# A change to a kernel

A Trainium2 kernel in raw Bass. Each change is traced through the code before it is run; then its result is given, and at the end why.

## The inputs

From the reference program:

~~~python
kernel_name = 'mk_adj_resnorm_d2_adj_r2_90cfc2'
~~~

The reference program's inputs, by name, type and shape:

~~~text
x: float32 [4096, 128]
adj: float32 [4096, 4096]
L0_gnn_x2: float32 [4096, 128]
L0_gnn_eps1: float32 [1]
L0_gnn_eps2: float32 [1]
L0_gnn_W1: float32 [3, 128, 128]
L0_gnn_b1: float32 [3, 128]
L0_gnn_W2: float32 [3, 128, 128]
L0_gnn_b2: float32 [3, 128]
L0_gnn_Wm: float32 [128, 256]
L0_gnn_bm: float32 [128]
L1_gnn_gcn_w: float32 [128, 128]
L1_gnn_gcn_b: float32 [128]
L1_gnn_ln_g: float32 [128]
L1_gnn_ln_b: float32 [128]
L1_gnn_w_in: float32 [128, 512]
L1_gnn_conv_w: float32 [256, 4]
L1_gnn_conv_b: float32 [256]
L1_gnn_w_xp: float32 [256, 40]
L1_gnn_w_dt: float32 [8, 256]
L1_gnn_b_dt: float32 [256]
L1_gnn_A_log: float32 [256, 16]
L1_gnn_D_skip: float32 [256]
L1_gnn_w_out: float32 [256, 128]
~~~

## The kernel

This version passes the check below. Parts that the changes do not touch are left out, as marked.

~~~python
from contextlib import ExitStack
import concourse.bass as bass
from concourse import mybir
F32 = mybir.dt.float32
F32R = mybir.dt.float32r
ALU = mybir.AluOpType
ACT = mybir.ActivationFunctionType
P = 128
N = 4096
D = 128
TILE = 512
TILES = N // TILE
KB = N // P
CH = 4
CHUNKS = KB // CH
CHC = CH * TILE
Q = 4
GROUPS = TILE // 32
RG = TILE // P
LAYERS = 3
DI = 256
H = 2
S = 16
R = 8
TAPS = 4
EPS = 1e-5
def wait(eng, sem, value):
    if not isinstance(value, int) or value > 0:
        eng.wait_ge(sem, value)
AT = dict(pool_rs=2, pool_tail_rs=8, pool_dt=11, act_hn=5, act_hT=6, act_silu=9, act_bc=10,
          act_sp=11, act_exp=13, act_tail=11, dve_g=1, dve_bc=9, dve_sp=12, dve_gate=3, dve_tail=7, pe_tr=3,
          pe_z=6, pe_dbc=7, pe_dt=9, pe_turn=3, pe_out=5, act_B=-1, act_g=1, act_start=1, act_skip=2, act_y=7)
SUMS = ((), (), (), (), (), (0, 1), (2, 3), (4,), (5,), (6,), (7,), (8,), (9,), (10,), (11,), (12,), (13,))
LATE = ((14,), (15,))
FILL = (3, 4, 3, 0, 0, 0, 3, 10, 9)
CONV = (0, 0, 0, 0, 2, 1, 5, 0, 0, 0, 0, 0, 0, 0, 0, 0)
PLAN = (3, 2, 3, 2, 0, 1, 1, 0, 0, 3, 3, 5, 1, 3, 3, 2)
POOL = (1, 3, 5, 7, 9, 11, 13, 15)
SPREADS = (1, 0, 3, 2, 5, 4, 7, 6, 9, 8, 11, 10, 13, 12, 15, 14)
POOL_AFTER = 3
def gnn_mamba(nc, x, adj, x2, eps1, eps2, W1, b1, W2, b2, Wm, bm, gcn_w, gcn_b, ln_g, ln_b, w_in, conv_w,
              conv_b, w_xp, w_dt, b_dt, A_log, D_skip, w_out, out):
    POOL_B = POOL
    ctx = ExitStack()
    with ctx:
        def sem(name):
            return ctx.enter_context(nc.semaphore(name))
        def sb(name, shape, dt=F32, stack=ctx):
            return stack.enter_context(nc.sbuf_tensor(name, shape, dt))
        adjT = nc.dram_tensor("adjT", ((TILES - 1) * CHUNKS * P, CHC), F32, kind="Internal").ap()
        mid = nc.dram_tensor("mid", (N, D), F32, kind="Internal").ap()
        ident = sb("ident", [P, P])
        neg_half = sb("neg_half", [P, RG])
        eps_ln = sb("eps_ln", [P, RG])
        zero = sb("zero", [P, 1])
        ones = sb("ones", [P, P])
        neg_one = sb("neg_one", [P, RG])
        gcn_w_sb = sb("gcn_w_sb", [P, D])
        gcn_b_sb = sb("gcn_b_sb", [P, D])
        bm_sb = sb("bm_sb", [P, D])
        ln_g_sb = sb("ln_g_sb", [P, 1])
        ln_b_sb = sb("ln_b_sb", [P, 1])
        w_in_sb = sb("w_in_sb", [P, 2 * DI])
        conv_w_sb = sb("conv_w_sb", [P, H, TAPS])
        conv_b_sb = sb("conv_b_sb", [P, H])
        w_xp_sb = sb("w_xp_sb", [P, H, P])
        w_dt_sb = sb("w_dt_sb", [P, DI])
        w_cv_sb = sb("w_cv_sb", [P, H, TAPS, P])
        b_dt_sb = sb("b_dt_sb", [P, H])
        A_sb = sb("A_sb", [P, H, S])
        D_sb = sb("D_sb", [P, H])
        w_out_sb = sb("w_out_sb", [P, H, D])
        eps_sb = sb("eps_sb", [P, 2])
        bias_sb = sb("bias_sb", [P, 2, LAYERS])
        stats = sb("stats", [P, RG, 6])
        stat_in = sb("stat_in", [P, 1])
        mv = sb("mv", [P, RG, 2])
        ve = sb("ve", [P, RG])
        rs = sb("rs", [P, RG])
        mr = sb("mr", [P, RG])
        nb = sb("nb", [P, RG])
        stats2 = sb("stats2", [P, RG, 6])
        mv2 = sb("mv2", [P, RG, 2])
        ve2 = sb("ve2", [P, RG])
        rs2 = sb("rs2", [P, RG])
        mr2 = sb("mr2", [P, RG])
        nb2 = sb("nb2", [P, RG])
        res = [sb(f"res{i}", [P, RG, D]) for i in range(2)]
        state = sb("state", [P, S, H])
        xm = sb("xm", [P, KB, D])
        A = ExitStack()
        xh = [sb(f"xh{k}", [P, KB, D], F32R, A) for k in range(2)]
        xl = [sb(f"xl{k}", [P, KB, D], F32R, A) for k in range(2)]
        ah = [sb(f"ah{k}", [P, CHC], F32R, A) for k in range(2)]
        al = [sb(f"al{k}", [P, CHC], F32R, A) for k in range(2)]
        NROWS = 4
        rows = [sb(f"rows{k}", [P, GROUPS, P], F32, A) for k in range(NROWS)]
        at = [sb(f"at{k}", [P, CH, TILE], F32, A) for k in range(2)]
        w_nat = sb("w_nat", [P, 2 * LAYERS + 2, D], F32, A)
        w_T = sb("w_T", [P, 2 * LAYERS + 2, D], F32, A)
        A1 = ExitStack()
        xs = [xm, sb("xs1", [P, KB, D], F32, A1)]
        A1.close()
        hid = [[sb(f"hid{k}_{l}", [P, TILE], F32, A) for l in range(LAYERS + 1)] for k in range(2)]
        ysum = sb("ysum", [P, RG, D], F32, A)
        xn = sb("xn", [P, RG, D], F32, A)
        A.close()
        B = ExitStack()
        NADJ = 4
        adjc = [sb(f"adjc{k}", [P, CH, TILE], F32, B) for k in range(NADJ)]
        sel = sb("sel", [P, 2 * S], F32R, B)
        w_dth = sb("w_dth", [P, DI], F32R, B)
        w_dtl = sb("w_dtl", [P, DI], F32R, B)
        axT = sb("axT", [P, TILE], F32, B)
        g = sb("g", [P, RG, D], F32, B)
        hn = sb("hn", [P, RG, D], F32, B)
        hT = sb("hT", [P, TAPS - 1 + TILE], F32, B)
        u = [sb(f"u{k}", [P, H, TILE], F32, B) for k in range(2)]
        sz = [sb(f"sz{k}", [P, RG, DI], F32, B) for k in range(2)]
        sp_a = sb("sp_a", [P, H, TILE], F32, B)
        sp_r = sb("sp_r", [P, H, TILE], F32, B)
        dt_ = [sb(f"dt{k}", [P, H, TILE], F32, B) for k in range(2)]
        dtu = [sb(f"dtu{k}", [P, H, TILE], F32, B) for k in range(2)]
        bc = [sb(f"bc{k}", [P, TILE], F32R, B) for k in range(2)]
        NDA, NPR, NHS = 4, 4, 4
        LAG = 4
        dA = [sb(f"dA{k}", [P, H, 1 + TILE], F32, B) for k in range(NDA)]
        dBuV = [sb(f"dBuV{k}", [P, H, 1 + TILE], F32, B) for k in range(2)]
        dBuP = [sb(f"dBuP{k}", [P, H, 1 + TILE], F32, B) for k in range(2)]
        hs = [sb(f"hs{k}", [P, H, 1 + TILE], F32, B) for k in range(NHS)]
        pr = [sb(f"pr{k}", [P, H, TILE], F32, B) for k in range(NPR)]
        skip = sb("skip", [P, H, TILE], F32, B)
        yg = sb("yg", [P, RG, DI], F32, B)
        y = sb("y", [P, H, TILE], F32, B)
        b_sb = [sb(f"b_sb{k}", [P, TILE], F32, B) for k in range(2)]
        o_n = sb("o_n", [P, RG, D], F32, B)
        B.close()
        yT = ctx.enter_context(nc.psum_tensor("yT", [P, 2 * TILE], F32))
        bank = [yT[:, 0:TILE], yT[:, TILE:]]
        bank += [ctx.enter_context(nc.psum_tensor(f"bank{i}", [P, TILE], F32)) for i in range(2, 8)]
        acc = [bank[0], bank[1]]
        lay = [bank[2], bank[3]]
        mrg = bank[4][:, :].rearrange("p (g d) -> p g d", g=RG)
        accB, M0, M1 = bank[7], bank[2], bank[3]
        BB = bank[6]
        CC = [bank[5]] * (S - 1) + [bank[4]]
        O = bank[4][:, :].rearrange("p (g d) -> p g d", g=RG)
        M0g = M0[:, :].rearrange("p (g d) -> p g d", g=RG)
        weights_in = sem("weights_in")
        consts_set = sem("consts_set")
        XP = 4
        x_in = [sem(f"x_in{k}") for k in range(2 * XP)]
        x_high, x_low = sem("x_high"), sem("x_low")
        weights_turned, weights_T_ready = sem("weights_turned"), sem("weights_T_ready")
        rows_in = [sem(f"rows_in{k}") for k in range(NROWS)]
        chunk_turned = sem("chunk_turned")
        chunk_stored = [sem(f"chunk_stored{k}") for k in range(2)]
        chunk_high, chunk_low = sem("chunk_high"), sem("chunk_low")
        chunk_multiplied = sem("chunk_multiplied")
        ax_summed = [sem(f"ax_summed{k}") for k in range(2)]
        layer_in = [sem(f"layer_in{k}") for k in range(2)]
        layer_product, layer_out = sem("layer_product"), sem("layer_out")
        stacks_merged = sem("stacks_merged")
        bm_added, x_added = sem("bm_added"), sem("x_added")
        a_stats, a_mean_var = sem("a_stats"), sem("a_mean_var")
        a_var_eps, a_inv_dev = sem("a_var_eps"), sem("a_inv_dev")
        x1_normed, x1_stored, x_tile_in = sem("x1_normed"), sem("x1_stored"), sem("x_tile_in")
        small_prep = sem("small_prep")
        w_in_turned, w_in_tapped = sem("w_in_turned"), sem("w_in_tapped")
        w_taps_turned, w_taps_ready = sem("w_taps_turned"), sem("w_taps_ready")
        engines_through = sem("engines_through")
        x1_in = sem("x1_in")
        x1_tile_in = [sem(f"x1_tile_in{k}") for k in range(2)]
        adjT_in = [sem(f"adjT_in{k}") for k in range(NADJ)]
        adjT_multiplied = sem("adjT_multiplied")
        ax1_summed, ax1_ready = sem("ax1_summed"), sem("ax1_ready")
        gcn_product, gcn_relu = sem("gcn_product"), sem("gcn_relu")
        f_stats, f_mean_var, f_var_eps, f_inv_dev = sem("f_stats"), sem("f_mean_var"), sem("f_var_eps"), sem("f_inv_dev")
        f_mean_scaled, f_mean_negated, f_normed = sem("f_mean_scaled"), sem("f_mean_negated"), sem("f_normed")
        h_turned, history_kept, h_ready = sem("h_turned"), sem("history_kept"), sem("h_ready")
        conv_summed, z_product = sem("conv_summed"), sem("z_product")
        u_ready, gate_ready = sem("u_ready"), sem("gate_ready")
        bcdt_product, bcdt_high, bcdt_low = sem("bcdt_product"), sem("bcdt_high"), sem("bcdt_low")
        dt_product = sem("dt_product")
        sp_abs_relu = sem("sp_abs_relu")
        sp_exp, sp_one_plus, sp_log = sem("sp_exp"), sem("sp_one_plus"), sem("sp_log")
        sp_error, sp_corrected, dt_ready = sem("sp_error"), sem("sp_corrected"), sem("dt_ready")
        dtu_ready = sem("dtu_ready")
        B_spread, C_spread, B_copied = sem("B_spread"), sem("C_spread"), sem("B_copied")
        dA_ready, start_set = sem("dA_ready"), sem("start_set")
        dBu_by_dve, dBu_by_pool = sem("dBu_by_dve"), sem("dBu_by_pool")
        scanned, state_kept = sem("scanned"), sem("state_kept")
        C_multiplied, summed = sem("C_multiplied"), sem("summed")
        skip_ready, y_turned, y_ready = sem("skip_ready"), sem("y_turned"), sem("y_ready")
        y_gated, projected = sem("y_gated"), sem("projected")
        o_stats, o_mean_var, o_var_eps, o_inv_dev = sem("o_stats"), sem("o_mean_var"), sem("o_var_eps"), sem("o_inv_dev")
        o_mean_scaled, o_mean_negated, o_normed = sem("o_mean_scaled"), sem("o_mean_negated"), sem("o_normed")
        out_stored = sem("out_stored")
        zeroed, selectors_ready, w_dt_parts = sem("zeroed"), sem("selectors_ready"), sem("w_dt_parts")
        WLOADS = 32
        XB = KB // XP
        def nB(n):
            return sum(1 for k in POOL_B if k < n)
        NPB = len(POOL_B)
        NVB = S - NPB
        def dve_slot(n, par):
            return (n - nB(n) + NVB * par) % 2
        def pool_slot(n, par):
            return (nB(n) + NPB * par) % 2
        def dBu(n, par):
            return dBuP[pool_slot(n, par)] if n in POOL_B else dBuV[dve_slot(n, par)]
        def stage_a_over(eng):
            eng.wait_ge(engines_through, 3)
            eng.wait_ge(ax1_summed, 1)
        block = ctx.enter_context(nc.Block())
        def load_rows(eng, quads, it, c):
            for q in quads:
                src = adj[bass.ds(it * TILE, TILE), TILE * c + P * q:TILE * c + P * q + P].rearrange("(g i) c -> i g c", g=GROUPS)
                eng.dma_start(rows[c % NROWS][32 * q:32 * q + 32, :, :], src).then_inc(rows_in[c % NROWS], 16)
        @block.sync
        def _(sp):
            def load_x(part):
                tiles = slice(XB // CH * part, XB // CH * (part + 1))
                for k, src in enumerate((x, x2)):
                    sp.dma_start(xs[k][:, XB * part:XB * (part + 1), :].rearrange("p (t m) d -> p t (m d)", m=CH),
                                 src.rearrange("(t p m) d -> p t (m d)", p=P, m=CH)[:, tiles])\
                        .then_inc(x_in[2 * part + k], 16)
            load_rows(sp, (0, 1), 0, 0)
            load_x(0)
            for c in range(1, NROWS):
                load_rows(sp, (0, 1), 0, c)
                load_x(c)
            def stage_a(it, store):
                for c in range(CHUNKS):
                    sp.wait_ge(chunk_turned, CHUNKS * it + c + 1)
                    if store:
                        sp.dma_start(adjT[bass.ds(((it - 1) * CHUNKS + c) * P, P), :],
                                     at[c % 2][:, :, :].rearrange("p m t -> p (m t)")).then_inc(chunk_stored[c % 2], 16)
                    after = it + (c + NROWS) // CHUNKS
                    load_rows(sp, (0, 1), 0 if isinstance(after, int) and after == TILES else after, (c + NROWS) % CHUNKS)
            stage_a(0, False)
# ... lines 242 to 253 left out
            def load_adj(a, chunks):
                for c in chunks:
                    wait(sp, adjT_multiplied, CHUNKS * (a - 1) + c - NADJ + 1)
                    sp.dma_start(adjc[c % NADJ][:, :, :].rearrange("p m t -> p (m t)"),
                                 adjT[bass.ds(((a - 1) * CHUNKS + c) * P, P), :]).then_inc(adjT_in[c % NADJ], 16)
            def load_res(b, par):
                wait(sp, projected, b - 1)
                sp.dma_start(res[par][:, :, :], mid[bass.ds(b * TILE, TILE), :].rearrange("(g p) d -> p g d", g=RG))\
                    .then_inc(x1_tile_in[par], 16)
            def store(b):
                sp.wait_ge(o_normed, RG * (b + 1))
                sp.dma_start(out[bass.ds(b * TILE, TILE), :].rearrange("(g p) d -> p g d", g=RG), o_n[:, :, :])\
                    .then_inc(out_stored, 16)
            def window(b, par, tail, adj_):
                load_res(b, par)
                if adj_:
                    load_adj(b + 2, range(0, CHUNKS - 2))
                if tail:
                    store(b - 1)
                if adj_:
                    load_adj(b + 2, range(CHUNKS - 2, CHUNKS))
# ... lines 275 to 290 left out
            def load(dst, src):
                loads.append(dst)
                pool.dma_start(dst, src).then_inc(weights_in, 16)
# ... lines 294 to 332 left out
            def load_res(it, par):
                pool.dma_start(res[par][:, :, :], x[bass.ds(it * TILE, TILE), :].rearrange("(g p) d -> p g d", g=RG))\
                    .then_inc(x_tile_in, 16)
            def norm(it):
                pool.wait_ge(a_mean_var, it + 1)
                nc.gpsimd.tensor_tensor(ve[:, :], mv[:, :, 1], eps_ln[:, :], ALU.add).then_inc(a_var_eps, 1)
                pool.wait_ge(a_var_eps, it + 1)
                nc.gpsimd.tensor_tensor(rs[:, :], ve[:, :], neg_half[:, :], ALU.pow).then_inc(a_inv_dev, 1)
                pool.wait_ge(x1_normed, it + 1)
                pool.dma_start(mid[bass.ds(it * TILE, TILE), :].rearrange("(g p) d -> p g d", g=RG), xn[:, :, :])\
                    .then_inc(x1_stored, 16)
                pool.wait_ge(x1_stored, 16 * it + 16)
                pool.dma_start(xm[:, bass.ds(it * CH, CH), :].rearrange("p m d -> p (m d)"),
                               mid[bass.ds(it * TILE, TILE), :].rearrange("(p m) d -> p (m d)", m=CH)).then_inc(x1_in, 16)
# ... lines 347 to 356 left out
            def front_rs(a):
                pool.wait_ge(f_mean_var, a + 1)
                nc.gpsimd.tensor_tensor(ve[:, :], mv[:, :, 1], eps_ln[:, :], ALU.add).then_inc(f_var_eps, 1)
                pool.wait_ge(f_var_eps, a + 1)
                nc.gpsimd.tensor_tensor(rs[:, :], ve[:, :], neg_half[:, :], ALU.pow).then_inc(f_inv_dev, 1)
                pool.wait_ge(f_inv_dev, a + 1)
                nc.gpsimd.tensor_tensor(mr[:, :], mv[:, :, 0], rs[:, :], ALU.mult).then_inc(f_mean_scaled, 1)
                pool.wait_ge(f_mean_scaled, a + 1)
                nc.gpsimd.tensor_tensor(nb[:, :], mr[:, :], neg_one[:, :], ALU.mult).then_inc(f_mean_negated, 1)
            def front_dt(a, par, step):
                if step == 0:
                    pool.wait_ge(sp_error, a + 1)
                    nc.gpsimd.tensor_tensor(dt_[par][:, :, :], dt_[par][:, :, :], sp_a[:, :, :], ALU.subtract)\
                        .then_inc(sp_corrected, 1)
                elif step == 1:
                    pool.wait_ge(sp_corrected, a + 1)
                    nc.gpsimd.tensor_tensor(dt_[par][:, :, :], dt_[par][:, :, :], sp_r[:, :, :], ALU.add).then_inc(dt_ready, 1)
                else:
                    pool.wait_ge(dt_ready, a + 1)
                    nc.gpsimd.tensor_tensor(dtu[par][:, :, :], dt_[par][:, :, :], u[par][:, :, :], ALU.mult)\
                        .then_inc(dtu_ready, 1)
            def tail_rs(b):
                pool.wait_ge(o_mean_var, b + 1)
                nc.gpsimd.tensor_tensor(ve2[:, :], mv2[:, :, 1], eps_ln[:, :], ALU.add).then_inc(o_var_eps, 1)
                pool.wait_ge(o_var_eps, b + 1)
                nc.gpsimd.tensor_tensor(rs2[:, :], ve2[:, :], neg_half[:, :], ALU.pow).then_inc(o_inv_dev, 1)
                pool.wait_ge(o_inv_dev, b + 1)
                nc.gpsimd.tensor_tensor(mr2[:, :], mv2[:, :, 0], rs2[:, :], ALU.mult).then_inc(o_mean_scaled, 1)
                pool.wait_ge(o_mean_scaled, b + 1)
                nc.gpsimd.tensor_tensor(nb2[:, :], mr2[:, :], neg_one[:, :], ALU.mult).then_inc(o_mean_negated, 1)
            def window(b, par, tail, front):
                for n in range(S):
                    if n in POOL_B:
                        pool.wait_ge(B_copied, NPB * b + nB(n) + 1)
                        wait(pool, scanned, S * b + (n - POOL_AFTER if n >= POOL_AFTER else -1) + 1)
                        pool.wait_ge(dtu_ready, b + 1)
                        nc.gpsimd.tensor_tensor(dBu(n, par)[:, :, 1:], dtu[par][:, :, :],
                                                b_sb[pool_slot(n, par)][:, :].unsqueeze(1).to_broadcast([P, H, TILE]),
                                                ALU.mult).then_inc(dBu_by_pool, 1)
                    if front and n == AT['pool_rs']:
                        front_rs(b + 1)
                    if tail and n == AT['pool_tail_rs']:
                        tail_rs(b - 1)
                    if front and 0 <= n - AT['pool_dt'] < 3:
                        front_dt(b + 1, 1 - par, n - AT['pool_dt'])
# ... lines 402 to 414 left out
        def _(act):
# ... lines 416 to 418 left out
            def x_hi(part):
                blocks = slice(XB * part, XB * (part + 1))
                for k in range(2):
                    act.wait_ge(x_in[2 * part + k], 16)
                    nc.scalar.activation(xh[k][:, blocks, :], xs[k][:, blocks, :], ACT.Copy).then_inc(x_high, 1)
            def hi(it, c):
                n = CHUNKS * it + c
                act.wait_ge(chunk_turned, n + 1)
                wait(act, chunk_multiplied, n - 1)
                nc.scalar.activation(ah[c % 2][:, :], at[c % 2][:, :, :].rearrange("p m t -> p (m t)"), ACT.Copy)\
                    .then_inc(chunk_high, 1)
            def first(it):
                for k in range(2):
                    act.wait_ge(ax_summed[k], it + 1)
                    nc.scalar.activation(hid[k][0][:, :], acc[k][:, :], ACT.Identity, scale=eps_sb[:, k:k + 1])\
                        .then_inc(layer_in[k], 1)
            def layer(it, l):
                for k in range(2):
                    act.wait_ge(layer_product, 2 * (LAYERS * it + l) + k + 1)
                    nc.scalar.activation(hid[k][l + 1][:, :], lay[k][:, :], ACT.Relu, bias=bias_sb[:, k, l:l + 1])\
                        .then_inc(layer_out, 1)
            def stage_a(it, mlp):
                for c in range(CHUNKS):
                    hi(it, c)
                    if not mlp and c in (0, 2, 4):
                        x_hi(c // 2 + 1)
                    after = it + (c + NROWS) // CHUNKS
                    load_rows(act, (2, 3), 0 if isinstance(after, int) and after == TILES else after, (c + NROWS) % CHUNKS)
                    if mlp and c == 0:
                        first(it - 1)
                    if mlp and c in (2, 3, 4):
                        layer(it - 1, c - 2)
# ... lines 451 to 479 left out
            def front_ax(a):
                act.wait_ge(ax1_summed, a + 1)
                wait(act, gcn_product, a)
                nc.scalar.activation(axT[:, :], accB[:, :], ACT.Copy).then_inc(ax1_ready, 1)
            def front_relu(a):
                act.wait_ge(gcn_product, a + 1)
                wait(act, f_normed, RG * a)
                nc.scalar.activation(g[:, :, :], M0g, ACT.Relu).then_inc(gcn_relu, 1)
            def front_hn(a):
                act.wait_ge(f_mean_negated, a + 1)
                wait(act, h_turned, a)
                for q in range(RG):
                    nc.scalar.activation(hn[:, q, :], g[:, q, :], ACT.Identity, bias=nb[:, q:q + 1],
                                         scale=rs[:, q:q + 1]).then_inc(f_normed, 1)
            def front_hT(a):
                act.wait_ge(h_turned, a + 1)
                wait(act, z_product, H * a)
                nc.scalar.activation(hT[:, 0:TAPS - 1], hT[:, TILE:TILE + TAPS - 1], ACT.Copy).then_inc(history_kept, 1)
                act.wait_ge(history_kept, a + 1)
                nc.scalar.activation(hT[:, TAPS - 1:], M1[:, :], ACT.Identity, bias=ln_b_sb[:, :], scale=ln_g_sb[:, :])\
                    .then_inc(h_ready, 1)
            def front_silu(a, par):
                wait(act, y_gated, a - 1)
                for h, m in enumerate((M0, M1)):
                    act.wait_ge(conv_summed, H * a + h + 1)
                    nc.scalar.activation(u[par][:, h, :], m[:, :], ACT.Silu, bias=conv_b_sb[:, h:h + 1]).then_inc(u_ready, 1)
                for h, m in enumerate((M0, M1)):
                    act.wait_ge(z_product, H * a + h + 1)
                    nc.scalar.activation(sz[par][:, 2 * h:2 * h + 2, :].rearrange("p q d -> p (q d)"), m[:, :], ACT.Silu)\
                        .then_inc(gate_ready, 1)
                act.preload_act_table_set("natural_log_exp_and_others")
            def front_bc(a, par):
                act.wait_ge(bcdt_product, a + 1)
                wait(act, C_spread, S * (a - 1))
                nc.scalar.activation(bc[par][:, :], M0[:, :], ACT.Copy).then_inc(bcdt_high, 1)
# ... lines 515 to 528 left out
            def skip_term(b, par):
                wait(act, summed, S * (b - 1) + 1)
                for h in range(H):
                    nc.scalar.activation(skip[:, h, :], u[par][:, h, :], ACT.Copy, scale=D_sb[:, h:h + 1])\
                        .then_inc(skip_ready, 1)
            def tail_copy(b):
                for h in range(H):
                    act.wait_ge(y_turned, H * b + h + 1)
                    if h == 0:
                        wait(act, projected, b)
                    nc.scalar.activation(y[:, h, :], bank[h], ACT.Copy).then_inc(y_ready, 1)
            def window(b, par, tail, front):
                for n in range(S + (0 if front else LAG)):
                    k = n - LAG
                    if k >= 0 or tail:
                        act.wait_ge(scanned, S * b + k + 1)
                        nc.scalar.activation(state[:, k % S, :], hs[k % NHS][:, :, TILE], ACT.Copy)\
                            .then_inc(state_kept, 1)
                    if n < S:
                        if n == 0:
                            act.wait_ge(dt_ready, b + 1)
                        wait(act, scanned, S * b + n - NDA + 1)
                        for h in range(H):
                            nc.scalar.activation(dA[n % NDA][:, h, 1:], dt_[par][:, h, :], ACT.Exp,
                                                 scale=A_sb[:, h, n:n + 1]).then_inc(dA_ready, 1)
                    first = n - AT['act_start']
                    for k in range(first, S if n == S - 1 else min(first + 1, S - 1)):
                        if not 0 <= k < S:
                            continue
                        same = [j for j in range(-S, k) if (j % S in POOL_B) == (k in POOL_B)]
                        wait(act, scanned, S * b + same[-2] + 1)
                        wait(act, state_kept, S * (b - 1) + k + 1)
                        nc.scalar.activation(dBu(k, par)[:, :, 0], state[:, k, :], ACT.Copy).then_inc(start_set, 1)
                    k = n - AT['act_B']
                    if k in POOL_B:
                        act.wait_ge(B_spread, S * b + SPREADS.index(k) + 1)
                        wait(act, dBu_by_pool, NPB * b + nB(k) - 1)
                        nc.scalar.activation(b_sb[(nB(k) + NPB * par) % 2][:, :], BB[:, :], ACT.Copy).then_inc(B_copied, 1)
                    if front:
                        if n == 0:
                            front_ax(b + 1)
                        if n == AT['act_g']:
                            front_relu(b + 1)
                        if n == AT['act_hn']:
                            front_hn(b + 1)
                        if n == AT['act_hT']:
                            front_hT(b + 1)
                        if n == AT['act_silu']:
                            front_silu(b + 1, 1 - par)
                        if n == AT['act_bc']:
                            front_bc(b + 1, 1 - par)
                        if n == AT['act_sp']:
                            front_sp(b + 1, 1 - par, 0)
                        if n == AT['act_exp']:
                            front_sp(b + 1, 1 - par, 1)
                    if n == AT['act_skip']:
                        skip_term(b, par)
                    if tail and n == AT['act_y']:
                        tail_copy(b - 1)
                    if tail and n == AT['act_tail']:
                        tail_norm(b - 1)
            def tail_norm(b):
                act.wait_ge(o_mean_negated, b + 1)
                wait(act, out_stored, 16 * b)
                for q in range(RG):
                    nc.scalar.activation(o_n[:, q, :], O[:, q, :], ACT.Identity, bias=nb2[:, q:q + 1],
                                         scale=rs2[:, q:q + 1]).then_inc(o_normed, 1)
# ... lines 596 to 614 left out
        def _(dve):
            def x_lo(part):
                blocks = slice(XB * part, XB * (part + 1))
                for k in range(2):
                    dve.wait_ge(x_high, 2 * part + k + 1)
                    nc.vector.tensor_tensor(xl[k][:, blocks, :], xs[k][:, blocks, :], xh[k][:, blocks, :], ALU.subtract)\
                        .then_inc(x_low, 1)
# ... lines 622 to 637 left out
            def lo(it, c):
                n = CHUNKS * it + c
                dve.wait_ge(chunk_high, n + 1)
                wait(dve, chunk_multiplied, n - 1)
                nc.vector.tensor_tensor(al[c % 2][:, :], at[c % 2][:, :, :].rearrange("p m t -> p (m t)"),
                                        ah[c % 2][:, :], ALU.subtract).then_inc(chunk_low, 1)
# ... lines 644 to 659 left out
            def norm_apply(it):
                dve.wait_ge(a_inv_dev, it + 1)
                for q in range(RG):
                    last = nc.vector.tensor_scalar(xn[:, q, :], ysum[:, q, :], mv[:, q, 0:1], rs[:, q:q + 1],
                                                   ALU.subtract, ALU.mult)
                last.then_inc(x1_normed, 1)
# ... lines 666 to 701 left out
            def front_g(a):
                dve.wait_ge(gcn_relu, a + 1)
                for q in range(RG):
                    last = nc.vector.bn_stats(stats[:, q, :], g[:, q, :])
                last.then_inc(f_stats, 1)
                dve.wait_ge(f_stats, a + 1)
                nc.vector.tensor_copy(stat_in[:, :], stats[:, 0, 0:1])
                for q in range(RG):
                    last = nc.vector.bn_aggr(mv[:, q, :], stats[:, q, :])
                last.then_inc(f_mean_var, 1)
            def front_bclo(a, par):
                dve.wait_ge(bcdt_high, a + 1)
                low = slice(4 * S, P)
                nc.vector.tensor_tensor(bc[par][low, :], M0[low, :], bc[par][low, :], ALU.subtract).then_inc(bcdt_low, 1)
            def front_spd(a, par):
                dve.wait_ge(sp_log, a + 1)
                nc.vector.scalar_tensor_tensor(sp_a[:, :, :], dtu[par][:, :, :], -1.0, sp_a[:, :, :], ALU.add, ALU.subtract)\
                    .then_inc(sp_error, 1)
            def tail_gate(b, par):
                dve.wait_ge(summed, S * (b + 1))
                dve.wait_ge(gate_ready, 2 * b + 2)
                nc.vector.tensor_tensor(yg[:, :, :].rearrange("p q d -> p (q d)"), yT[:, :],
                                        sz[par][:, :, :].rearrange("p q d -> p (q d)"), ALU.mult).then_inc(y_gated, 1)
            def tail_stats(b, par):
                dve.wait_ge(projected, b + 1)
                for q in range(RG):
                    last = nc.vector.bn_stats(stats2[:, q, :], O[:, q, :])
                last.then_inc(o_stats, 1)
                dve.wait_ge(o_stats, b + 1)
                nc.vector.tensor_copy(stat_in[:, :], stats2[:, 0, 0:1])
                for q in range(RG):
                    last = nc.vector.bn_aggr(mv2[:, q, :], stats2[:, q, :])
                last.then_inc(o_mean_var, 1)
            def window(b, par, tail, front):
                for n in range(S + 2):
                    if n < S and n not in POOL_B:
                        dve.wait_ge(B_spread, S * b + SPREADS.index(n) + 1)
                        if n == 0:
                            dve.wait_ge(dtu_ready, b + 1)
                        wait(dve, scanned, S * b + n - 1)
                        nc.vector.tensor_tensor(dBuV[dve_slot(n, par)][:, :, 1:], dtu[par][:, :, :],
                                                BB[:, :].unsqueeze(1).to_broadcast([P, H, TILE]), ALU.mult)\
                            .then_inc(dBu_by_dve, 1)
                    k = n - 1
                    if 0 <= k < S:
                        dve.wait_ge(dA_ready, H * (S * b + k + 1))
                        if k in POOL_B:
                            dve.wait_ge(dBu_by_pool, NPB * b + nB(k) + 1)
                        else:
                            dve.wait_ge(dBu_by_dve, NVB * b + k - nB(k) + 1)
                        wait(dve, state_kept, S * b + k - NHS + 1)
                        wait(dve, C_multiplied, S * b + k - NHS + 1)
                        dve.wait_ge(start_set, S * b + k + 1)
                        flat = [a[:, :, :].rearrange("p h t -> p (h t)") for a in (hs[k % NHS], dA[k % NDA], dBu(k, par))]
                        nc.vector.tensor_tensor_scan(flat[0], flat[1], flat[2], zero[:, :], ALU.mult, ALU.add)\
                            .then_inc(scanned, 1)
                    k = n - 2
                    if k >= 0:
                        dve.wait_ge(C_spread, S * b + k + 1)
                        dve.wait_ge(scanned, S * b + k + 1)
                        wait(dve, summed, S * b + k - NPR + 1)
                        nc.vector.tensor_tensor(pr[k % NPR][:, :, :], hs[k % NHS][:, :, 1:],
                                                CC[k][:, :].unsqueeze(1).to_broadcast([P, H, TILE]), ALU.mult)\
                            .then_inc(C_multiplied, 1)
                    if front:
                        if n == AT['dve_g']:
                            front_g(b + 1)
                        if n == AT['dve_bc']:
                            front_bclo(b + 1, 1 - par)
                        if n == AT['dve_sp']:
                            front_spd(b + 1, 1 - par)
                    if tail:
                        if n == AT['dve_gate']:
                            tail_gate(b - 1, 1 - par)
                        if n == AT['dve_tail']:
                            tail_stats(b - 1, 1 - par)
# ... lines 778 to 787 left out
            dve.wait_ge(dt_ready, 1)
            nc.vector.tensor_tensor(dtu[0][:, :, :], dt_[0][:, :, :], u[0][:, :, :], ALU.mult).then_inc(dtu_ready, 1)
            dve.wait_ge(zeroed, 2 + NDA)
            window(0, 0, False, True)
            window(1, 1, True, True)
            with dve.Fori(0, 2) as i:
                window(2 * i + 2, 0, True, True)
                window(2 * i + 3, 1, True, True)
            window(6, 0, True, True)
            window(7, 1, True, False)
            tail_gate(TILES - 1, 1)
            tail_stats(TILES - 1, 1)
        @block.tensor
        def _(pe):
            mm = nc.tensor.matmul
            def chunk(it, c):
                n = CHUNKS * it + c
                pe.wait_ge(chunk_low, n + 1)
                for k in range(2):
                    if c == 0:
                        wait(pe, layer_in[k], it)
                    if isinstance(it, int) and it == 0 and CH * c % XB == 0:
                        pe.wait_ge(x_low, 2 * (CH * c // XB) + k + 1)
                    for m in range(CH):
                        b = CH * c + m
                        cols = slice(m * TILE, (m + 1) * TILE)
                        for j, (w, v) in enumerate(((xh[k], ah), (xl[k], ah), (xh[k], al))):
                            last = mm(acc[k][:, :], w[:, b, :], v[c % 2][:, cols], start=(b == 0 and j == 0),
                                      stop=(b == KB - 1 and j == 2))
                    if c == CHUNKS - 1:
                        last.then_inc(ax_summed[k], 1)
                        if k == 1:
                            pe.wait_ge(ax_summed[1], it + 1)
                            pe.sem_inc(chunk_multiplied, 1)
                    elif k == 1:
                        last.then_inc(chunk_multiplied, 1)
            def layer(it, l):
                for k in range(2):
                    if l == 0:
                        pe.wait_ge(layer_in[k], it + 1)
                        pe.wait_ge(weights_T_ready, 2)
                    else:
                        pe.wait_ge(layer_out, 2 * (LAYERS * it + l - 1) + k + 1)
                    mm(lay[k][:, :], w_T[:, LAYERS * k + l, :], hid[k][l][:, :], start=True, stop=True).then_inc(layer_product, 1)
            def merge(it):
                pe.wait_ge(layer_out, 2 * LAYERS * (it + 1))
                for q in range(RG):
                    for k in range(2):
                        last = mm(mrg[:, q, :], hid[k][LAYERS][:, P * q:P * q + P], w_T[:, 2 * LAYERS + k, :],
                                  start=(k == 0), stop=(k == 1))
                last.then_inc(stacks_merged, 1)
            def weights():
                pe.wait_ge(weights_in, 16 * WLOADS)
                pe.wait_ge(consts_set, 4)
                for j in range(2 * LAYERS + 2):
                    nc.tensor.transpose(bank[5 + j // 4][:, D * (j % 4):D * (j % 4) + D], w_nat[:, j, :], ident[:, :])\
                        .then_inc(weights_turned, 1)
                for h in range(H):
                    nc.tensor.transpose(bank[7][:, P * h:P * h + P], w_in_sb[:, P * h:P * h + P], ident[:, :]).then_inc(w_in_turned, 1)
            def stage_a(it, mlp):
                for c in range(CHUNKS):
                    chunk(it, c)
                    if mlp and c < LAYERS:
                        layer(it - 1, c)
                    if mlp and c == LAYERS:
                        merge(it - 1)
                    if not mlp and c == CHUNKS - 3:
                        weights()
            stage_a(0, False)
            with pe.Fori(1, TILES) as it:
                stage_a(it, True)
            pe.wait_ge(w_in_tapped, H * TAPS)
            pe.wait_ge(weights_T_ready, 2)
            for h in range(H):
                for k in range(TAPS):
                    nc.tensor.transpose(bank[5 + h][:, P * k:P * k + P], w_nat[:, TAPS * h + k, :], ident[:, :])\
                        .then_inc(w_taps_turned, 1)
            def adj_tile0(blocks):
                for b in blocks:
                    c, m = b // CH, b % CH
                    if m == 0:
                        pe.wait_ge(chunk_turned, CHUNKS * TILES + c + 1)
                        pe.wait_ge(x1_in, 16 * (c + 1))
                    last = mm(accB[:, :], xm[:, b, :], at[c % 2][:, m, :], start=(b == 0), stop=(b == KB - 1))
                    if b == KB - 1:
                        last.then_inc(ax1_summed, 1)
                    elif m == CH - 1:
                        last.then_inc(chunk_multiplied, 1)
            adj_tile0(range(1))
            for l in range(LAYERS):
                layer(TILES - 1, l)
                adj_tile0(range(l + 1, l + 2))
            merge(TILES - 1)
            adj_tile0(range(LAYERS + 1, KB))
            def adj_blocks(a, b0, b1):
                for b in range(b0, b1):
                    c, m = b // CH, b % CH
                    if m == 0:
                        pe.wait_ge(adjT_in[c % NADJ], 16 * (CHUNKS // NADJ * (a - 1) + c // NADJ + 1))
                    if b == 0:
                        wait(pe, ax1_ready, a)
                    last = mm(accB[:, :], xm[:, b, :], adjc[c % NADJ][:, m, :], start=(b == 0), stop=(b == KB - 1))
                    if b == KB - 1:
                        last.then_inc(ax1_summed, 1)
                        pe.wait_ge(ax1_summed, a + 1)
                        pe.sem_inc(adjT_multiplied, 1)
                    elif m == CH - 1:
                        last.then_inc(adjT_multiplied, 1)
            def front_gcn(a):
                pe.wait_ge(ax1_ready, a + 1)
                wait(pe, sp_abs_relu, 4 * a)
                for q in range(RG):
                    mm(M0g[:, q, :], axT[:, P * q:P * q + P], gcn_w_sb[:, :], start=True, stop=False)
                    last = mm(M0g[:, q, :], ones[0:1, :], gcn_b_sb[0:1, :], start=False, stop=True)
                last.then_inc(gcn_product, 1)
            def front_tr(a):
                pe.wait_ge(f_normed, RG * (a + 1))
                for q in range(RG):
                    last = nc.tensor.transpose(M1[:, P * q:P * q + P], hn[:, q, :], ident[:, :])
                last.then_inc(h_turned, 1)
            def front_xc(a, j0, j1):
                for j in range(j0, j1):
                    h, k = j // TAPS, j % TAPS
                    if j == 0:
                        pe.wait_ge(h_ready, a + 1)
                        pe.wait_ge(gcn_relu, a + 1)
                    last = mm((M0, M1)[h][:, :], w_cv_sb[:, h, k, :], hT[:, k:k + TILE], start=(k == 0), stop=(k == TAPS - 1))
                    if k == TAPS - 1:
                        last.then_inc(conv_summed, 1)
            def front_z(a, h):
                m = (M0, M1)[h]
                pe.wait_ge(u_ready, H * a + h + 1)
                for j in range(2):
                    q = 2 * h + j
                    last = mm(m[:, DI * j:DI * j + DI], hT[:, TAPS - 1 + P * q:TAPS - 1 + P * q + P], w_in_sb[:, DI:],
                              start=True, stop=True)
                last.then_inc(z_product, 1)
            def front_dbc(a, par):
                pe.wait_ge(gate_ready, 2 * a + 2)
                pe.wait_ge(u_ready, H * (a + 1))
                for h in range(H):
                    last = mm(M0[:, :], w_xp_sb[:, h, :], u[par][:, h, :], start=(h == 0), stop=(h == 1))
                last.then_inc(bcdt_product, 1)
            def front_dtp(a, par):
                pe.wait_ge(bcdt_low, a + 1)
                for h, m in enumerate((M1, M0)):
                    mm(m[:, :], w_dth[:, P * h:P * h + P], bc[par][:, :], start=True, stop=False)
                    mm(m[:, :], w_dtl[:, P * h:P * h + P], bc[par][:, :], start=False, stop=True).then_inc(dt_product, 1)
            def spread_B(b, p, par):
                n = SPREADS[p]
                if p == 0:
                    pe.wait_ge(bcdt_low, b + 1)
                k, bb = (SPREADS[p - 1], b) if p else (SPREADS[-1], b - 1)
                if not (isinstance(bb, int) and bb < 0):
                    if k in POOL_B:
                        pe.wait_ge(B_copied, NPB * bb + nB(k) + 1)
                    else:
                        pe.wait_ge(dBu_by_dve, NVB * bb + k - nB(k) + 1)
                mm(BB[:, :], sel[:, n:n + 1].to_broadcast([P, P]), bc[par][:, :], start=True, stop=True).then_inc(B_spread, 1)
            def spread_C(b, n, par):
                if n == S - 1:
                    wait(pe, o_normed, RG * b)
                else:
                    wait(pe, C_multiplied, S * b + n if n else S * b - 1)
                mm(CC[n][:, :], sel[:, S + n:S + n + 1].to_broadcast([P, P]), bc[par][:, :], start=True, stop=True).then_inc(C_spread, 1)
            def add_turned(src, h, first=False, last=False):
                for q in range(RG):
                    m = mm(yT[:, DI * q + P * h:DI * q + P * h + P], src[:, h, P * q:P * q + P], ident[:, :], is_transpose=True,
                           start=first and h == 0 and q % 2 == 0, stop=last and h == 1 and q % 2 == 1)
                return m
            def sum_skip(b):
                pe.wait_ge(skip_ready, H * (b + 1))
                wait(pe, y_ready, H * b)
                for h in range(H):
                    add_turned(skip, h, first=True)
            def sum_state(b, n):
                pe.wait_ge(C_multiplied, S * b + n + 1)
                for h in range(H):
                    last = add_turned(pr[n % NPR], h, last=n == S - 1)
                last.then_inc(summed, 1)
            def tail_turn(b):
                pe.wait_ge(y_gated, b + 1)
                for h in range(H):
                    for q in range(RG):
                        last = nc.tensor.transpose(bank[h][:, P * q:P * q + P], yg[:, q, P * h:P * h + P], ident[:, :])
                    last.then_inc(y_turned, 1)
            def tail_out(b, par, groups):
                if groups[0] == 0:
                    pe.wait_ge(y_ready, H * (b + 1))
                    wait(pe, o_normed, RG * b)
                    pe.wait_ge(C_multiplied, S * (b + 1))
                    pe.wait_ge(x1_tile_in[par], 8 * (b - par) + 16)
                for q in groups:
                    mm(O[:, q, :], ident[:, :], res[par][:, q, :], start=True, stop=False)
                    for h in range(H):
                        last = mm(O[:, q, :], y[:, h, P * q:P * q + P], w_out_sb[:, h, :], start=False, stop=(h == 1))
                if groups[-1] == RG - 1:
                    last.then_inc(projected, 1)
            def window(b, par, tail, front, adj_):
                for n in range(S + 1):
                    if n + 2 < S:
                        spread_B(b, n + 2, par)
                    elif front and n < S:
                        spread_B(b + 1, n + 2 - S, 1 - par)
                    if front:
                        if n == 0:
                            front_gcn(b + 1)
                        if n == AT['pe_tr']:
                            front_tr(b + 1)
                        front_xc(b + 1, sum(CONV[:n]), sum(CONV[:n + 1]))
                        if n == AT['pe_z']:
                            front_z(b + 1, 0)
                            front_z(b + 1, 1)
                        if n == AT['pe_dbc']:
                            front_dbc(b + 1, 1 - par)
                        if n == AT['pe_dt']:
                            front_dtp(b + 1, 1 - par)
                    if tail and 0 <= n - AT['pe_out'] < 2:
                        half = RG // 2 * (n - AT['pe_out'])
                        tail_out(b - 1, 1 - par, range(half, half + RG // 2))
                    if adj_ and n < S:
                        adj_blocks(b + 2, sum(PLAN[:n]), sum(PLAN[:n + 1]))
                    if n > 0:
                        spread_C(b, n - 1, par)
                    if tail and n < len(LATE):
                        for k in LATE[n]:
                            sum_state(b - 1, k)
                    if tail and n == AT['pe_turn']:
                        tail_turn(b - 1)
                    for k in SUMS[n]:
                        if k == 0:
                            sum_skip(b)
                        sum_state(b, k)
            pe.wait_ge(w_taps_ready, H)
            pe.wait_ge(w_dt_parts, 2)
            def fill(k):
                adj_blocks(1, sum(FILL[:k]), sum(FILL[:k + 1]))
            fill(0)
            front_gcn(0)
            fill(1)
            front_tr(0)
            fill(2)
            front_xc(0, 0, TAPS)
            fill(3)
            front_xc(0, TAPS, H * TAPS)
            fill(4)
            front_z(0, 0)
            front_z(0, 1)
            fill(5)
            front_dbc(0, 0)
            fill(6)
            front_dtp(0, 0)
            fill(7)
            pe.wait_ge(selectors_ready, 4)
            spread_B(0, 0, 0)
            spread_B(0, 1, 0)
            fill(8)
            window(0, 0, False, True, True)
            window(1, 1, True, True, True)
            with pe.Fori(0, 2) as i:
                window(2 * i + 2, 0, True, True, True)
                window(2 * i + 3, 1, True, True, True)
            window(6, 0, True, True, False)
            window(7, 1, True, False, False)
            for late in LATE:
                for k in late:
                    sum_state(TILES - 1, k)
            tail_turn(TILES - 1)
            tail_out(TILES - 1, 1, range(RG))
_INS = ['x', 'adj', 'L0_gnn_x2', 'L0_gnn_eps1', 'L0_gnn_eps2', 'L0_gnn_W1', 'L0_gnn_b1', 'L0_gnn_W2', 'L0_gnn_b2',
        'L0_gnn_Wm', 'L0_gnn_bm', 'L1_gnn_gcn_w', 'L1_gnn_gcn_b', 'L1_gnn_ln_g', 'L1_gnn_ln_b', 'L1_gnn_w_in',
        'L1_gnn_conv_w', 'L1_gnn_conv_b', 'L1_gnn_w_xp', 'L1_gnn_w_dt', 'L1_gnn_b_dt', 'L1_gnn_A_log',
        'L1_gnn_D_skip', 'L1_gnn_w_out']
def kernel(**inputs):
    import numpy as np
    import concourse.bacc as bacc
    from concourse import mybir as _mybir
    from concourse.bass_utils import run_bass_kernel_spmd
    nc = bacc.Bacc("TRN2", target_bir_lowering=False, num_devices=1)
    arrays, args = {}, []
    for name in _INS:
        a = np.ascontiguousarray(inputs[name])
        arrays[f"in_{name}"] = a
        args.append(nc.dram_tensor(f"in_{name}", a.shape, _mybir.dt.from_np(a.dtype), kind="ExternalInput").ap())
    out = nc.dram_tensor("out", (4096, 128), _mybir.dt.float32, kind="ExternalOutput").ap()
    gnn_mamba(nc, *args, out)
    r = run_bass_kernel_spmd(nc, [arrays], core_ids=[0])
    return r.results[0]["out"]
~~~

## The check

Each version is built for the chip and then run in the instruction-level simulator with its race detector on. The run must end, and the outputs must be finite and agree with the reference within bounds. A version can fail by a data race, a semaphore race, a deadlock, NaN or inf, wrong values, a read of memory that it has not written, or a refusal by the build. The simulator fills memory that was never written with NaN and refuses most reads of bytes that still belong to an earlier tile.

## Change 1, to the kernel above

~~~diff
--- before.py
+++ after.py
@@ -35,9 +35,10 @@
 FILL = (3, 4, 3, 0, 0, 0, 3, 10, 9)
 CONV = (0, 0, 0, 0, 2, 1, 5, 0, 0, 0, 0, 0, 0, 0, 0, 0)
 PLAN = (3, 2, 3, 2, 0, 1, 1, 0, 0, 3, 3, 5, 1, 3, 3, 2)
-POOL = (1, 3, 5, 7, 9, 11, 13, 15)
-SPREADS = (1, 0, 3, 2, 5, 4, 7, 6, 9, 8, 11, 10, 13, 12, 15, 14)
+POOL = ()
+SPREADS = tuple(range(S))
 POOL_AFTER = 3
+AHEAD = 1
 def gnn_mamba(nc, x, adj, x2, eps1, eps2, W1, b1, W2, b2, Wm, bm, gcn_w, gcn_b, ln_g, ln_b, w_in, conv_w,
               conv_b, w_xp, w_dt, b_dt, A_log, D_skip, w_out, out):
     POOL_B = POOL
@@ -985,10 +986,10 @@
                     last.then_inc(projected, 1)
             def window(b, par, tail, front, adj_):
                 for n in range(S + 1):
-                    if n + 2 < S:
-                        spread_B(b, n + 2, par)
+                    if n + AHEAD < S:
+                        spread_B(b, n + AHEAD, par)
                     elif front and n < S:
-                        spread_B(b + 1, n + 2 - S, 1 - par)
+                        spread_B(b + 1, n + AHEAD - S, 1 - par)
                     if front:
                         if n == 0:
                             front_gcn(b + 1)
@@ -1039,8 +1040,8 @@
             front_dtp(0, 0)
             fill(7)
             pe.wait_ge(selectors_ready, 4)
-            spread_B(0, 0, 0)
-            spread_B(0, 1, 0)
+            for p in range(AHEAD):
+                spread_B(0, p, 0)
             fill(8)
             window(0, 0, False, True, True)
             window(1, 1, True, True, True)
~~~

### Trace

1. The diff, hunk by hunk.
 - Constants: `POOL = ()`, `SPREADS = tuple(range(S))`, new `AHEAD = 1`. These touch `nB`, `NPB`, `NVB`, the slots of `dBuV`, `dBuP` and `b_sb`, and semaphores `B_spread`, `B_copied`, `dBu_by_dve`, `dBu_by_pool`.
 - PE `window`: `spread_B` moves from two places ahead to one. It touches `BB` (bank 6) and `bc`.
 - Prologue: one spread, not two, before `fill(8)`.

2. Names and counts. `S = 16` is a module constant above `SPREADS`, so `range(S)` resolves. `nB(n)` sums an empty generator and gives 0; `NPB = 0`, `NVB = 16`. `dve_slot(n, par) = (n + 16*par) % 2 = n % 2`. `dBu` always takes the `dBuV` arm, and `SPREADS.index(n) = n`. `B_copied` and `dBu_by_pool` lose both their increments and their waits: the Pool arm, the ACT copy (`if k in POOL_B`), and the PE and DVE waits on them all sit under the same test. No orphan wait remains.

3. Are all 16 spreads issued once, in order? Window 0: the prologue gives p=0; n=0..14 give p=1..15; n=15 takes the `elif` and gives `spread_B(1, 0, 1)`; n=16 fails `n < S`. Window 7 has no front, so it ends at p=15. Total 128. DVE waits `B_spread >= 16*b + n + 1`, which is exactly spread n of window b.

4. Single buffer `BB`: can a spread overwrite values still being read? Spread p waits `dBu_by_dve >= 16*bb + k + 1` with k=p-1, or k=15 and bb=b-1 when p=0. For b=0, p=0 the guard `bb < 0` skips it. For p=8 the wait is 16b+8, the completion of DVE's product 7. DVE is now `BB`'s only reader within windows, so write and read alternate. A matmul here is `start=True, stop=True`, leaving no accumulation dependence.

5. `dBuV` slots now recur every 2 places. Columns 1: are written after `wait(dve, scanned, S*b + n - 1)`, which means scans through n-2. Column 0 is written by ACT: `same` holds every j, so `same[-2] = k-2` and the wait is `scanned >= S*b + k - 1`, scans through k-2. For b=1, k=0: 15, covering n=14 of window 0, also slot 0. For k=15: 16b+14, scan 13, slot 1. The scan then waits on `dBu_by_dve` (16b+k+1) and `start_set`. Both halves of each slot are ordered.

6. Those ACT waits are tighter than with alternate slots. Does ACT now wait for a scan that needs ACT itself? At step n, ACT sets start n-1 after scan n-3. DVE performs scan n-3 at step n-2, needing start n-3 from ACT step n-2. At n=15, starts 14 and 15 need scans 12 and 13; scan 13 needs start 13 from ACT step 14. No self-cycle here.

7. The cross-engine cycle needs the front places too.
 - PE step 3, `front_tr`, waits for ACT step 5 `front_hn`. ACT 5 needs scan 2, done in DVE step 3; its product 3 needs spread 3 from PE step 2. `front_g` on DVE step 1 and `front_rs` on Pool are earlier.
 - PE step 4, `front_xc` j=0, waits for ACT 6 `h_ready`. That needs scan 3 in DVE step 4, whose spread 4 is at the start of PE 3. The preceding C multiply 1 needs PE 2's `spread_C`.
 - PE step 5, `tail_out`, waits for ACT 7 `y_ready`. That needs scan 4, DVE 5, spread 5 from the start of PE 4; DVE 4's multiply 2 needs PE 3.
 
8. The tightest place is PE step 6: `front_z` waits `u_ready`, set in ACT step 9. ACT 9 places start 8 and waits for scan 6. Scan 6 stands in DVE step 7 after product 7, and product 7 needs spread 7. With AHEAD=1 spread 7 is issued at the head of PE step 6, before `front_z`, and waits only for product 6. DVE 6's multiply 4 needs `spread_C(b, 4)` at the end of PE 5. DVE 7 then stops at multiply 5, whose C spread follows `front_z`, yet scan 6 has already been issued ahead of it. ACT 9 proceeds, `u_ready` rises, PE moves on.

9. Later places. PE 7, `front_dbc`, needs ACT 9 as well; `gate_ready` follows the two z products of PE 6. PE 9, `front_dtp`, needs DVE 9 `front_bclo`, which needs ACT 10 `front_bc`; ACT 10's start 9 needs scan 7, DVE step 8. DVE 12 `front_spd` needs `sp_log`, from `front_sp` (partly left out), called on ACT at 11 and 13; ACT 13's start 12 needs scan 10, DVE step 11, already past. PE 12's `spread_C(b, 11)` waits for multiply 10, which precedes `front_spd`.

10. Window boundary. PE 15 spreads B 0 of b+1 after product 15 at the start of DVE 15; `bcdt_low` was raised at DVE 9. PE 16 spreads C 15, so DVE 17 finishes. In the next window, PE 0 spread 1 waits for product 0, which waits `dtu_ready`; Pool makes that at its steps 11 to 13 after `sp_error`, and Pool has no other wait left there except `front_rs` and `tail_rs`, fed by DVE 1 and 7. ACT 0 wants only scan 12 of the window before. It closes.

11. Removed Pool waits: do Pool's remaining writes lose an ordering? `front_dt` writes `dtu[1-par]` after `sp_error`, from the DVE queue, where window b-1's products stand earlier and were followed by scans waited on elsewhere. Its `dt_` readers on ACT are the exponentials, ahead of the `front_sp` work that feeds `sp_error`. `front_rs` reuse is ordered through `gcn_relu`'s wait on `f_normed`; `tail_rs` reuse through `tail_out`'s wait on `o_normed`. None depended on `scanned` or `B_copied` waits on Pool.

12. `bc[par]` reuse: `front_bc` waits `C_spread >= S*(a-1)`. For a=b+1 that covers all of window b-1, the last user of `bc[1-par]`, and its B spreads precede its C spreads on PE. The TensorE page of the Trainium skill says matmuls start and complete in program order. Spread 0 of b+1, at PE 15, reads the new contents after `bcdt_low`.

13. Legality and values. DVE reads `BB` (one PSUM input) and `dtu` (SBUF), as it already did for even n, so the skill's limit of one PSUM tensor input holds. Odd n now use the same operation, dt·u·B, the product Pool made. No allocation grows; `dBuP` and `b_sb` are merely idle.

14. Weighing: no fault was found. The riskiest place is PE step 6, where spread 7 must come out before `front_z`; `spread_B(b, n + AHEAD, par)` at the head of the step closes it. The remaining doubt lies in the left-out parts such as `front_sp`. The forecast is a pass.

Verdict before the run: it passes the check (chance of passing: 90 in 100).

### Result

The version passed the check. It also gave the right result on a Trainium2 chip.

## Why change 1 passed

A near version deadlocked:

~~~text
DeadlockException: Deadlock detected!
simulate(): machine quiescent with 26 timeline(s) still parked — deadlock:
  core 0 I-1409: parked on SemWait { wait: SyncWait { sync_type: semaphore, id: 154, ant_name: Some("ax1_summed"), wait_mode: sem_ge_imm, wait_value: Some(3), wait_reg: None }, receive_overhead_ns: 4 }
  core 0 I-2981: parked on SemWait { wait: SyncWait { sync_type: semaphore, id: 185, ant_name: Some("C_spread"), wait_mode: sem_ge_imm, wait_value: Some(15), wait_reg: None }, receive_overhead_ns: 11 }
[cut]
~~~

From that version to this one:

~~~diff
--- before.py
+++ after.py
@@ -39,4 +39,5 @@
 SPREADS = tuple(range(S))
 POOL_AFTER = 3
+AHEAD = 1
 def gnn_mamba(nc, x, adj, x2, eps1, eps2, W1, b1, W2, b2, Wm, bm, gcn_w, gcn_b, ln_g, ln_b, w_in, conv_w,
               conv_b, w_xp, w_dt, b_dt, A_log, D_skip, w_out, out):
@@ -986,8 +987,8 @@
             def window(b, par, tail, front, adj_):
                 for n in range(S + 1):
-                    if n + 2 < S:
-                        spread_B(b, n + 2, par)
+                    if n + AHEAD < S:
+                        spread_B(b, n + AHEAD, par)
                     elif front and n < S:
-                        spread_B(b + 1, n + 2 - S, 1 - par)
+                        spread_B(b + 1, n + AHEAD - S, 1 - par)
                     if front:
                         if n == 0:
@@ -1040,6 +1041,6 @@
             fill(7)
             pe.wait_ge(selectors_ready, 4)
-            spread_B(0, 0, 0)
-            spread_B(0, 1, 0)
+            for p in range(AHEAD):
+                spread_B(0, p, 0)
             fill(8)
             window(0, 0, False, True, True)
~~~

The easiest place to break is the window boundary: one `BB` is reused under a PE that also feeds the C spreads. `spread_B` waits until the previous spread's reader has finished, and with `POOL = ()` that reader is always DVE's product.

In the near version, PE step 15 of window 0 calls `spread_B(1, 1, 1)`, which waits for `dBu_by_dve` to reach 17, that is product 0 of window 1. DVE reaches that product only after its steps 16 and 17. Step 16 multiplies by C 14 and waits for `C_spread` 15, but `spread_C(b, 14)` stands later in PE step 15. The message's `C_spread` wait of 15 is likely this multiply. The `ax1_summed` wait of 3 fits ACT's `front_ax(2)`: the last `PLAN` blocks also follow the spread in PE step 15.

`AHEAD = 1` makes PE step 15 issue `spread_B(b + 1, 0, ...)`, which needs only `bcdt_low` from DVE step 9 and product 15 at the head of DVE step 15. Spread 1 moves to PE step 0 of the next window, after C 14 and C 15 are out.

In the original kernel the spread at place 1 waited on `B_copied`, an ACT copy that needs neither the C 14 nor the C 15 multiply. The deciding rule comes from the code's queue order and waits; the message agrees.

The trace in hindsight. Step 10 decided it: spread 0 after product 15 at PE 15, C 15 at PE 16, spread 1 only in the next window. That is the chain the near version breaks. Step 14 ranks PE step 6 as riskiest, while the near run points to the boundary.

Step 10 is false in "ACT 0 wants only scan 12 of the window before": ACT step 0 also waits `dt_ready` at `b + 1`, and with a front `front_ax` waits `ax1_summed` at `a + 1`. The last adjacency blocks for that sum sit in PE step 15, so they still arrive.

Step 9 leaned on the left-out `front_sp`. The simulator run settles the deadlock doubt for this version; the chip run, reported separately, gave the right result.

To carry over. When a change moves the reader of a single-buffered operand to another engine, recheck at the window boundary how far ahead the producer runs: its wait for that reader must not stand before work on its own queue that the reader's engine needs first.
